# Timetable of the shared layer-norm normalisation for batch 1's attention input and batch 2's first FFN input

A Trainium2 kernel in Tile, reviewed for correctness before it was run.

## The reference

~~~python
import numpy as np
import jax
import jax.numpy as jnp
def _softmax(x, axis=-1):
    return jax.nn.softmax(x, axis=axis)
def _gelu(x):
    return jax.nn.gelu(x, approximate=True)
def _silu(x):
    return jax.nn.silu(x)
def _sigmoid(x):
    return jax.nn.sigmoid(x)
def _layernorm(x, axis=-1, eps=1e-05):
    m = jnp.mean(x, axis=axis, keepdims=True)
    v = jnp.var(x, axis=axis, keepdims=True)
    return (x - m) / jnp.sqrt(v + eps)
def _scatter_add(tgt, idx, src, axis=0):
    return tgt.at[idx].add(src)
def _segment_sum(src, seg, n):
    return jax.ops.segment_sum(src, seg, n)
kernel_name = 'mk_macaron_d1_jaxref_r8_867f2d'
def setup_inputs(seed: int=0):
    np.random.seed(seed)
    _w = jnp.asarray
    def _L0_attn_setup():
        import jax, jax.numpy as jnp
        import numpy as np
        B, L, D = (2, 256, 128)
        H, HD = (16, 64)
        LD = 32
        key = jax.random.key(seed)
        ks = jax.random.split(key, 6)
        s = lambda fan_in: 1.0 / np.sqrt(fan_in)
        x_bld = jax.random.normal(ks[0], (B, L, D), dtype=jnp.float32)
        Wq = jax.random.normal(ks[1], (D, H, HD), dtype=jnp.float32) * s(D)
        Wkv_down = jax.random.normal(ks[2], (D, LD), dtype=jnp.float32) * s(D)
        Wk_up = jax.random.normal(ks[3], (LD, H, HD), dtype=jnp.float32) * s(LD)
        Wv_up = jax.random.normal(ks[4], (LD, H, HD), dtype=jnp.float32) * s(LD)
        Wout = jax.random.normal(ks[5], (H, HD, D), dtype=jnp.float32) * s(H * HD)
        return {'x_bld': x_bld, 'Wq': Wq, 'Wkv_down': Wkv_down, 'Wk_up': Wk_up, 'Wv_up': Wv_up, 'Wout': Wout}
    _L0_attn_in = _L0_attn_setup()
    def _L0_ffn_setup():
        import jax, jax.numpy as jnp
        import numpy as np
        INT4_QMAX = 7.0
        def simulate_quantize_int4(w):
            scale = jnp.max(jnp.abs(w)) / INT4_QMAX
            q = jnp.clip(jnp.round(w / scale), -8.0, 7.0)
            return q * scale
        key = jax.random.key(seed)
        k_x, k_w, k_bias, k_a, k_b = jax.random.split(key, 5)
        d_in, features, rank = (128, 128, 16)
        x = jax.random.normal(k_x, (4, 1024, d_in), dtype=jnp.float32)
        kernel = jax.random.normal(k_w, (d_in, features), dtype=jnp.float32)
        bias = jax.random.normal(k_bias, (features,), dtype=jnp.float32)
        a = jax.random.normal(k_a, (d_in, rank), dtype=jnp.float32) * (1.0 / np.sqrt(d_in))
        b = jax.random.normal(k_b, (rank, features), dtype=jnp.float32) * 0.01
        return {'x': x, 'kernel': kernel, 'bias': bias, 'a': a, 'b': b}
    _L0_ffn_in = _L0_ffn_setup()
    _d = {'L0_attn_x_bld': _L0_attn_in['x_bld'], 'L0_attn_Wq': _L0_attn_in['Wq'], 'L0_attn_Wkv_down': _L0_attn_in['Wkv_down'], 'L0_attn_Wk_up': _L0_attn_in['Wk_up'], 'L0_attn_Wv_up': _L0_attn_in['Wv_up'], 'L0_attn_Wout': _L0_attn_in['Wout'], 'L0_ffn_kernel': _L0_ffn_in['kernel'], 'L0_ffn_bias': _L0_ffn_in['bias'], 'L0_ffn_a': _L0_ffn_in['a'], 'L0_ffn_b': _L0_ffn_in['b']}
    _x0 = _d['L0_attn_x_bld']
    _d['L0_attn_x_bld'] = jax.random.normal(jax.random.fold_in(jax.random.key(seed), 1), (16, 512, 128), dtype=_x0.dtype)
    del _x0
    return _d
def reference(L0_attn_x_bld, L0_attn_Wq, L0_attn_Wkv_down, L0_attn_Wk_up, L0_attn_Wv_up, L0_attn_Wout, L0_ffn_kernel, L0_ffn_bias, L0_ffn_a, L0_ffn_b):
    def _L0_attn_ref(x_bld, Wq, Wkv_down, Wk_up, Wv_up, Wout):
        import jax, jax.numpy as jnp
        import numpy as np
        B, L, D = (2, 256, 128)
        H, HD = (16, 64)
        LD = 32
        q_blhd = jnp.einsum('bld,dhk->blhk', x_bld, Wq)
        latent_bll = jnp.einsum('bld,dc->blc', x_bld, Wkv_down)
        k_blhd = jnp.einsum('blc,chk->blhk', latent_bll, Wk_up)
        v_blhd = jnp.einsum('blc,chk->blhk', latent_bll, Wv_up)
        attn = jnp.einsum('bqhd,bkhd->bhqk', q_blhd, k_blhd) / jnp.sqrt(jnp.asarray(HD, dtype=x_bld.dtype))
        l = x_bld.shape[1]
        mask = (jnp.arange(l)[None, :] <= jnp.arange(l)[:, None])[None, None]
        neg_inf = jnp.finfo(attn.dtype).min
        attn = jax.nn.softmax(jnp.where(mask, attn, neg_inf), axis=-1)
        y_blhd = jnp.einsum('bhqk,bkhd->bqhd', attn, v_blhd)
        return jnp.einsum('bqhd,hdo->bqo', y_blhd, Wout)
    def _L0_ffn_ref(x, kernel, bias, a, b):
        import jax, jax.numpy as jnp
        import numpy as np
        INT4_QMAX = 7.0
        def simulate_quantize_int4(w):
            scale = jnp.max(jnp.abs(w)) / INT4_QMAX
            q = jnp.clip(jnp.round(w / scale), -8.0, 7.0)
            return q * scale
        w = simulate_quantize_int4(kernel)
        y = jnp.einsum('bsd,df->bsf', x, w) + bias
        lora = jnp.einsum('bsr,rf->bsf', jnp.einsum('bsd,dr->bsr', x, a), b)
        return y + lora
    x = L0_attn_x_bld
    x = x + 0.5 * _L0_ffn_ref(_layernorm(x, axis=-1), L0_ffn_kernel, L0_ffn_bias, L0_ffn_a, L0_ffn_b)
    x = x + _L0_attn_ref(_layernorm(x, axis=-1), L0_attn_Wq, L0_attn_Wkv_down, L0_attn_Wk_up, L0_attn_Wv_up, L0_attn_Wout)
    x = x + 0.5 * _L0_ffn_ref(_layernorm(x, axis=-1), L0_ffn_kernel, L0_ffn_bias, L0_ffn_a, L0_ffn_b)
    return x
_drawn_inputs = setup_inputs
def setup_inputs(seed=0):
    import zlib
    import numpy as np
    out = dict(_drawn_inputs(seed))
    spreads = {}
    factors = {'L0_ffn_a': 8.0, 'L0_ffn_b': 8.0}
    for name, (base, spread) in spreads.items():
        noise = np.random.default_rng([zlib.crc32(name.encode()), seed]).standard_normal(out[name].shape)
        drawn = base * np.exp(spread * noise) if base else spread * noise
        out[name] = jnp.asarray(drawn.astype(out[name].dtype))
    for name, factor in factors.items():
        out[name] = (out[name] * factor).astype(out[name].dtype)
    return out
~~~

## The kernel before

This version read memory that it had not written, or went out of bounds:

~~~text
RuntimeError: Attempt to read data for sbuf tensor mv_b1_172 (id: 57) accessed memory that's partially uninitialized
~~~

Parts that the change does not touch are left out, as marked.

~~~python
import math
from collections import deque
from contextlib import ExitStack
import concourse.bass as bass
import concourse.tile as tile
from concourse import bass_isa, mybir
from concourse.bass import ts
from concourse.masks import make_causal_mask, make_identity
from concourse._compat import with_exitstack
F32 = mybir.dt.float32
BF16 = mybir.dt.bfloat16
AF = mybir.ActivationFunctionType
ALU = mybir.AluOpType
AX = mybir.AxisListType
PSUM = bass.MemoryType.PSUM
P = 128
EPS = 1e-5
MASK = -1e30
ROUND = 12582912.0
@with_exitstack
def macaron_kernel(
    ctx: ExitStack,
# ... lines 23 to 34 left out
):
    nc = tc.nc
    B, L, D = x.shape
    LD = wkv.shape[1]
    R = ffn_b.shape[0]
    HD = 64
    H = wq_t.shape[0] // HD
    NT = L // P
    NW = H * HD // P
    HG = P // LD
    NG = H // HG
# ... lines 46 to 48 left out
    const = ctx.enter_context(tc.tile_pool(name="const", bufs=1))
    small = ctx.enter_context(tc.tile_pool(name="small", bufs=6))
    io = ctx.enter_context(tc.tile_pool(name="io", bufs=3))
    act2 = ctx.enter_context(tc.tile_pool(name="act2", bufs=2))
    probs = ctx.enter_context(tc.tile_pool(name="probs", bufs=2))
    dram = ctx.enter_context(tc.tile_pool(name="dram", bufs=4, space=bass.MemoryType.DRAM))
    ps_t = ctx.enter_context(tc.tile_pool(name="ps_t", bufs=4, space=PSUM))
    ps_s = ctx.enter_context(tc.tile_pool(name="ps_s", bufs=2, space=PSUM))
    def bank(name):
        return ps_t.tile([P, 512], F32, tag="tx", name=name)
    def two_banks(name):
        return ps_s.tile([P, 2, 512], F32, tag="sx", name=name)
# ... lines 61 to 65 left out
    def load_x(b):
        x_sb = io.tile([P, NT, D], F32, tag="x", name=f"x_{b}")
        nc.sync.dma_start(x_sb, x[b].rearrange("(t p) d -> p t d", p=P))
        return x_sb
    def load_blocks(src, name):
        z = act2.tile([P, L // LD, LD], F32, tag=f"z_{name[0]}", name=f"z_{name}", bufs=2 if name[0] == "a" else 1)
# ... lines 72 to 77 left out
    w_sb = const.tile([P, D], F32, tag="w_sb", name="w_sb")
    nc.scalar.dma_start(w_sb, ffn_w)
    a_sb = const.tile([R, D], F32, tag="a_sb", name="a_sb")
    nc.scalar.dma_start(a_sb, ffn_a_t)
    b_sb = const.tile([R, D], F32, tag="b_sb", name="b_sb")
    nc.scalar.dma_start(b_sb, ffn_b)
    bias_sb = const.tile([P, D], F32, tag="bias_sb", name="bias_sb")
    nc.scalar.dma_start(bias_sb, ffn_bias.partition_broadcast(P))
    wkv_sb = const.tile([P, LD], F32, tag="wkv_sb", name="wkv_sb")
    nc.scalar.dma_start(wkv_sb, wkv)
    def load_heads(src, n, name):
        t = const.tile([P, NW, n], F32, tag=name, name=name)
# ... lines 90 to 97 left out
    ident = const.tile([P, P], F32, tag="ident", name="ident")
    make_identity(nc, ident)
    ones_f = const.tile([P, P], F32, tag="ones_f", name="ones_f")
    nc.vector.memset(ones_f, 1.0)
    terms = []
    for k in range(2):
        t3 = const.tile([P, NT, P], BF16, tag=f"terms{k}", name=f"terms{k}")
        nc.gpsimd.memset(t3, 0.0)
        terms.append(t3)
    ones_u = const.tile([P, 2, P], BF16, tag="ones_u", name="ones_u")
    eps = const.tile([P, 1], F32, tag="eps", name="eps")
    nc.vector.memset(eps, EPS)
    centre = const.tile([P, P], F32, tag="centre", name="centre")
    nc.gpsimd.tensor_scalar(centre, ident, -1.0 / D, None, ALU.add)
    ident_b = const.tile([P, P], BF16, tag="ident_b", name="ident_b")
    nc.gpsimd.tensor_copy(ident_b, ident)
    eye_b = const.tile([P, LD], BF16, tag="eye_b", name="eye_b")
# ... lines 115 to 117 left out
    eye2_b = const.tile([P, 2, LD], BF16, tag="eye2_b", name="eye2_b")
    for k in range(2):
        nc.gpsimd.tensor_copy(eye2_b[:, k, :], eye_b)
    def picks():
        for u in range(2):
            pick = const.tile([P, 1], F32, tag=f"pick{u}", name=f"pick{u}")
# ... lines 124 to 127 left out
    mask_w = const.tile([P, NT, P], BF16, tag="mask_w", name="mask_w")
# ... lines 129 to 140 left out
    def split(v, n, name):
        c = const.tile([P, n], F32, tag=f"{name}_c", name=f"{name}_c")
        hi = const.tile([P, n], F32, tag=f"{name}_hi", name=f"{name}_hi")
        lo = const.tile([P, n], F32, tag=f"{name}_lo", name=f"{name}_lo")
# ... lines 145 to 149 left out
    def divisor(den, name):
        rden = const.tile([P, 1], F32, tag=f"{name}_r", name=f"{name}_r")
        nc.vector.reciprocal(rden, den)
        nden = const.tile([P, 1], F32, tag=f"{name}_n", name=f"{name}_n")
        nc.vector.tensor_scalar(nden, den, -1.0, None, ALU.mult)
        return (rden, *split(nden, 1, f"{name}_sd"))
    def divide(num, den, n, name):
        rden, d_hi, d_lo = den
        q = const.tile([P, n], F32, tag=f"{name}_q", name=f"{name}_q")
        nc.vector.tensor_scalar(q, num, rden, None, ALU.mult)
        q_hi, q_lo = split(q, n, f"{name}_sq")
        rest = const.tile([P, n], F32, tag=f"{name}_e", name=f"{name}_e")
# ... lines 162 to 167 left out
    seven = const.tile([P, 1], F32, tag="seven", name="seven")
    nc.vector.memset(seven, 7.0)
    seven = divisor(seven, "qs")
    w_eff = const.tile([P, D], F32, tag="w_eff", name="w_eff")
    def largest_of_rows():
        wmax = const.tile([P, 1], F32, tag="wmax", name="wmax")
        nc.vector.tensor_reduce(wmax, w_sb, AX.X, ALU.max, apply_absolute_value=True)
        return wmax
    def largest_weight(wmax):
        tp = take("wmax_t")
        nc.tensor.transpose(tp[:1, :P], wmax, ident)
        top = const.tile([1, 1], F32, tag="wtop", name="wtop")
        nc.vector.tensor_reduce(top, tp[:1, :P], AX.X, ALU.max)
        row = const.tile([1, P], F32, tag="wrow", name="wrow")
# ... lines 182 to 184 left out
        wmax_all = const.tile([P, 1], F32, tag="wmax_all", name="wmax_all")
# ... lines 186 to 194 left out
    w_mid = const.tile([P, D], F32, tag="w_mid", name="w_mid")
# ... lines 196 to 199 left out
    wqk = const.tile([P, NW, 2, LD], F32, tag="wqk", name="wqk")
    wqk_flat = wqk.rearrange("p t r c -> p (t r c)")
    wqk_raw = act2.tile([P, L], F32, tag="osb", name="wqk_raw", bufs=4)[:, : NW * 2 * LD].rearrange(
# ... lines 203 to 221 left out
    wvo = const.tile([P, NG, D], F32, tag="wvo", name="wvo")
# ... lines 223 to 237 left out
    wkv4 = const.tile([P, HG, LD], F32, tag="wkv4", name="wkv4")
# ... lines 239 to 244 left out
    COLUMNS = {"c": 0, "b": NT, "a": 2 * NT}
    def ln_tile(name):
        return {
            "name": name,
            "stats": small.tile([P, 3 * NT, nc.vector.BN_STATS_DIM], F32, tag="stats", name=f"st_{name}", bufs=4),
            "mv": small.tile([P, 3 * NT, 2], F32, tag="mv", name=f"mv_{name}", bufs=4),
            "y": small.tile([P, 3 * NT], F32, tag="y", name=f"y_{name}", bufs=4),
            "e": small.tile([P, 3 * NT], F32, tag="e", name=f"e_{name}", bufs=4),
            "r": small.tile([P, 3 * NT], F32, tag="r", name=f"r_{name}", bufs=4),
# ... lines 254 to 276 left out
    def ln_scale(src, name, ln):
        xn = act2.tile([P, NT, D], F32, tag="xn", name=f"xn_{name}")
# ... lines 279 to 281 left out
    def by_way_of_dram(src, name):
        there = dram.tile([L, D], F32, tag=f"blocks_{name[0]}", name=f"blocks_{name}", bufs=2)
        nc.sync.dma_start(there.rearrange("(t p) d -> p t d", p=P), src)
        return load_blocks(there, name)
    def turn_blocks(z, name, tag):
        xt = act2.tile([P, L], F32, tag=tag, name=f"{tag}_{name}")
        nc.vector.transpose(xt, z.rearrange("p n c -> p (n c)"))
        return xt
    def turn(src, name, tag):
# ... lines 291 to 293 left out
        xt = act2.tile([P, L], F32, tag=tag, name=f"{tag}_{name}")
        nc.scalar.copy(xt, tp[:, :L])
        return xt
    def with_bias(src, name, engine):
        xb = act2.tile([P, NT, D], F32, tag="xb", name=f"xb_{name}")
# ... lines 299 to 305 left out
    def ffn(xt, ln, xb, name, tag, bufs):
# ... lines 307 to 309 left out
        dst = io.tile([P, NT, D], F32, tag=tag, name=f"{tag}_{name}", bufs=bufs)
# ... lines 311 to 329 left out
    def first_front(st):
        la, lb, x_sb, x_t = early["a", 0], early["b", 0], xs.pop(0), st["xt"]
        xb = with_bias(x_sb, "a0", nc.gpsimd)
        x1 = st["x1"] = io.tile([P, NT, D], F32, tag="x1", name="x1_a0", bufs=5)
        xn = act2.tile([P, NT, D], F32, tag="xn", name="xn_b0")
        xnt = act2.tile([P, L], F32, tag="xnt_b", name="xnt_b_b0")
        kt = st["kt"] = act2.tile([P, L], F32, tag="kt", name="kt_0", bufs=3)
        q0 = st["qt", 0] = act2.tile([P, 2, L], F32, tag="qt", name="qt_0_0", bufs=4)
# ... lines 338 to 381 left out
    def queries(b, st, xnt, first):
        for g in range(first, NG):
            mp = take(f"qt_ps_{b}_{g}")
            product(mp, wqk_flat[:, ts(g, P)], xnt)
            if g % 2 == 0:
                st["qt", g] = act2.tile([P, 2, L], F32, tag="qt", name=f"qt_{b}_{g}", bufs=4)
# ... lines 388 to 392 left out
        lat = st["lat"] = act2.tile([P, NT, LD], F32, tag="lat", name=f"lat_{b}", bufs=3)
        nc.vector.tensor_copy(lat, mp)
        yield
    def front(b, st):
# ... lines 397 to 425 left out
        kt = st["kt"] = act2.tile([P, L], F32, tag="kt", name=f"kt_{b}", bufs=3)
# ... lines 427 to 429 left out
    FRONT_STEPS = (-31, -30.5, -28, -21, -19.25, -16, -16, -13, -9, -3.25, -2, -1, 3, 4, 5.75)
    SECOND_STEPS = (-5, -3.25, -2.25, -2, -1, 3, 4, 5.75)
    THIRD_STEPS = (-16, -16, -15, -14, -12.25, -12, -11.5, -9, -5) + FRONT_STEPS[9:]
    FOURTH_STEPS = (-22, -21.5, -20.5, -20) + FRONT_STEPS[4:]
    TAIL_STEPS = (1.75, 2.5, 2.75, 3.5, 7, 7, 7.75)
    NORMALISED_STEPS = (5, 6)
    def tail(b, st, late=False):
        x2 = io.tile([P, NT, D], F32, tag="x2", name=f"x2_{b}")
# ... lines 438 to 467 left out
    STEP = ((0, 0), (1, 0), (2, 0), (1, 1), (0, 1))
    T_BLOCKS = (((0, 0, 512, 0),), ((3, 384, 128, 0), (1, 128, 384, P)))
# ... lines 470 to 513 left out
    def probabilities(st, g, kind):
        if ("pt", kind, g) not in st:
            st["pt", kind, g] = probs.tile(
# ... lines 517 to 528 left out
    def find_maxima(sx, st, g, kind, u, pair):
        if ("nmax", g) not in st:
            st["nmax", g] = small.tile([P, NT, HG, 2], F32, tag="nmax", name=f"nmax_{st['b']}_{g}")
# ... lines 532 to 577 left out
            if t_at:
                exponentials(tt[k], *t_at, *t_kind, k)
        if n % STEPS == STEPS - 1:
            maxima(*s_at)
        if t_at:
            zeros(*t_at, *t_kind)
    def late_burst(t_at, i, apart=True):
        t_kind = STEP[i]
        name = f"tx_late{i}"
        tt = [[bank(name), bank(name)] if apart else two_banks(name), two_banks(name)]
        merge(*(t_parts([tt[k][:, j, :] for j in range(2)] if k or not apart else tt[k], *t_at, *t_kind, k)
                for k in range(2)))
        for k in range(2):
            exponentials(tt[k], *t_at, *t_kind, k)
            if i == 4:
                zeros(*t_at, *t_kind, ts(k, 2))
        if i < 4:
            zeros(*t_at, *t_kind)
    def maxima(st, g):
        t3 = terms[g // 2 % 2].rearrange("p i (h c) -> p (i h) c", c=LD)
        left = st["nmax", g].rearrange("p i h u -> p (i h) u")
        term = [t3[:, :, r : r + 4 : 3] for r in range(3)]
        rests = [small.tile([P, NT * HG, 2], F32, tag=f"rest{r}", name=f"rest{r}_{st['b']}_{g}") for r in range(2)]
        nc.gpsimd.tensor_copy(term[0], left)
        nc.gpsimd.tensor_tensor(rests[0], left, term[0], ALU.subtract)
        nc.gpsimd.tensor_copy(term[1], rests[0])
        nc.gpsimd.tensor_tensor(rests[1], rests[0], term[1], ALU.subtract)
        nc.gpsimd.tensor_copy(term[2], rests[1])
    def maxima_t(st, g):
        tp = take(f"mt_{st['b']}_{g}")
        for i in range(NT):
            product(tp[:, ts(i, P)], terms[g // 2 % 2][:, i, :], ident_b)
        rows = st["rows", g] = act2.tile([P, L], BF16, tag="rows", name=f"rows_{st['b']}_{g}", bufs=2)
        nc.scalar.copy(rows, tp)
    def add_01(st, g, k):
        if k == 0:
            st["b01", g] = probs.tile([P, 3, HG, P], F32, tag="b01", name=f"b01_{st['b']}_{g}")
        flat = [t.rearrange("p b k n -> p (b k n)")[:, ts(k, 6 * P)] for t in (
            st["b01", g], st["pt", 0, g][:, 1:], st["pt", 1, g][:, 1:])]
        nc.gpsimd.tensor_tensor(*flat, ALU.add)
    def add_2(st, g, u):
        b01 = st["b01", g + u][:, 1]
        nc.gpsimd.tensor_tensor(b01, b01, st["pt", 2, g][:, u], ALU.add)
    def add_23(st, g, u):
        both = st["b23", g + u] = probs.tile([P, HG, P], F32, tag="b23", name=f"b23_{st['b']}_{g + u}")
        nc.gpsimd.tensor_tensor(both, st["pt", 2, g][:, 2 + u], st["pt", 1, g + u][:, 0], ALU.add)
    def blocks(dst, w, tile_, start=False):
        for h in range(HG):
            mv = tile_[:, :, h, :]
            nc.tensor.matmul(
                dst[ts(h, LD), :].rearrange("p (b n) -> p b n", n=P), lhsT=w[h] if isinstance(w, list) else w,
                rhs=mv, start=start, stop=True, skip_group_check=True,
            )
    def of_group(st, g, u):
        return st["pt", 2, g].rearrange("p (b u) k n -> p u b k n", u=2)[:, u]
    def values(st, g, u, o_ps=None):
        keep, o_ps = o_ps is not None, o_ps or take(f"o_{st['b']}_{g + u}")
        p0, p1, lat = st["pt", 0, g + u], st["pt", 1, g + u], st["lat"]
        blocks(o_ps, lat[:, 0, :], p0, start=True)
        blocks(o_ps[:, P:], lat[:, 1, :], p1[:, 1:])
        blocks(o_ps[:, 256:], lat[:, 2, :], of_group(st, g, u))
        blocks(o_ps[:, 384:], lat[:, 3, :], p1[:, :1])
        if not keep:
            st["osb", g + u] = act2.tile([P, L], F32, tag="osb", name=f"osb_{st['b']}_{g + u}", bufs=4)
            nc.scalar.copy(st["osb", g + u], o_ps)
    def sum_products(st, g, u, s_ps):
        g1, w = g + u, ones_f[:, :LD]
        blocks(s_ps[:, :P], w, st["pt", 0, g1][:, :1], start=True)
        blocks(s_ps[:, P:], w, st["b01", g1])
        blocks(s_ps[:, 384:], w, st["b23", g1].unsqueeze(1))
    def sums(st, g, u):
        b, g1 = st["b"], g + u
        s_ps = take(f"s_{b}_{g1}")
        sum_products(st, g, u, s_ps)
        ssb = act2.tile([P, L], F32, tag="ssb", name=f"ssb_{b}_{g1}", bufs=3)
        nc.scalar.copy(ssb, s_ps)
        sums_d = dram.tile([HG, L], F32, tag="sums", name=f"sums_{b}_{g1}")
        for h in range(HG):
            nc.sync.dma_start(sums_d[h : h + 1], ssb[h * LD : h * LD + 1, :])
        st["sums", g1] = small.tile([P, HG * L // P], F32, tag="sum", name=f"sum_{b}_{g1}")
        nc.sync.dma_start(st["sums", g1], sums_d.rearrange("h n -> (h n)").rearrange("(p n) -> p n", p=P))
    def late_outputs(st, g, u, half, bank, keys_0):
        p0, p1 = st["pt", 0, g + u], st["pt", 1, g + u]
        if keys_0:
            parts = [(p0[:, 2 * half : 2 * half + 2], 0, 0)]
        elif half == 0:
            parts = [(p1[:, 1:2], 1, P)]
        else:
            parts = [(p1[:, 2:], 1, 0), (of_group(st, g, u), 2, 0), (p1[:, :1], 3, P)]
        for col in (256, 0):
            for n_, (tile_, j, q) in enumerate(parts):
                blocks(bank[:, col + q : col + q + P * tile_.shape[1]], ones_f[:, :LD] if col else st["lat"][:, j, :],
                       tile_, start=not keys_0 and col > 0 and n_ == 0)
    def divided(dst, out_, sums_):
        rec = act2.tile([P, L], F32, tag="ssb", name="late", bufs=3)[:, : dst.shape[1]]
        nc.vector.reciprocal(rec, sums_)
        nc.vector.tensor_tensor(dst, out_, rec, ALU.mult)
    def turned(st):
        if "ot" not in st:
            st["ot"] = act2.tile([P, NG, L], F32, tag="ot", name=f"ot_{st['b']}")
        return st["ot"]
    def reciprocals(st, g):
        rec = small.tile([P, HG * L // P], F32, tag="rec", name=f"rec_{st['b']}_{g}")
        nc.vector.reciprocal(rec, st["sums", g])
        recs = dram.tile([HG, L], F32, tag="recs", name=f"recs_{st['b']}_{g}")
        nc.sync.dma_start(recs.rearrange("h n -> (h n)").rearrange("(p n) -> p n", p=P), rec)
        rb = st["rb", g] = act2.tile([P, L], F32, tag="rb", name=f"rb_{st['b']}_{g}", bufs=3)
        for h in range(HG):
            nc.sync.dma_start(rb[ts(h, LD), :], recs[h : h + 1, :].partition_broadcast(LD))
    def normalise(st, g):
        nc.gpsimd.tensor_tensor(turned(st)[:, g, :], st["osb", g], st["rb", g], ALU.mult)
    def last_tail(st, yp):
        b = st["b"]
        x2 = io.tile([P, NT, D], F32, tag="x2", name=f"x2_{b}")
        ln = ln_tile(f"c{b}")
        tps = [bank(f"tp_c{b}") for _ in range(2)]
        xt = act2.tile([P, NT, P], F32, tag="xt_c", name=f"xt_c_c{b}")
        fp = bank(f"fp_c{b}").rearrange("p (t d) -> p t d", d=D)
        for u in range(2):
            nc.vector.tensor_tensor(
                x2[:, ts(u, 2), :], yp[u][:, : 2 * D].rearrange("p (t d) -> p t d", d=D), st["x1"][:, ts(u, 2), :], ALU.add
            )
            for t in (2 * u, 2 * u + 1):
                nc.tensor.transpose(tps[u][:, ts(t % 2, P)], x2[:, t, :], ident)
            nc.scalar.copy(xt[:, ts(u, 2), :], tps[u][:, : 2 * P].rearrange("p (t n) -> p t n", n=P))
        ln_stats(x2, ln, "c", range(NT))
        ln_rstd(ln, "c")
        xb = act2.tile([P, NT, D], F32, tag="xb", name=f"xb_c{b}")
        nc.vector.tensor_tensor(xb, x2, bias_bc, ALU.add)
        ln_newton(ln, "c")
        x3 = io.tile([P, NT, D], F32, tag="x3", name=f"x3_c{b}")
        for t in range(NT):
            nc.tensor.matmul(fp[:, t, :], lhsT=xt[:, t, :], rhs=w_mid, start=True, stop=True)
        for u in range(2):
            for t in (2 * u, 2 * u + 1):
                nc.vector.scalar_tensor_tensor(
                    x3[:, t, :], fp[:, t, :], rstd(ln, "c", t), xb[:, t, :], ALU.mult, ALU.add
                )
            queue = nc.scalar if u else nc.sync
            queue.dma_start(out[b].rearrange("(t p) d -> p t d", p=P)[:, ts(u, 2), :], x3[:, ts(u, 2), :])
    states = [{"b": b} for b in range(B)]
    groups = [(states[b], g) for b in range(B) for g in range(0, NG, 2)]
    N = len(groups)
    STEPS = len(STEP)
    LAG = STEPS + 1
    early = {("a", 0): ln_tile("a0"), ("b", 0): ln_tile("b0"), ("a", 1): ln_tile("a1"), ("b", 1): ln_tile("b1")}
    early["a", 2] = early["b", 1]
    first, second = first_front(states[0]), front(1, states[1])
    masks()
    wmax = largest_of_rows()
    ln_stats(xs[0], early["a", 0], "a", range(NT))
    ln_rstd(early["a", 0], "a")
    keep_clock(4)
    wmax_all = largest_weight(wmax)
    qscale = divide(wmax_all, seven, 1, "qs")
    ab = bank("ab")
    nc.tensor.matmul(ab[:, :D], lhsT=a_sb, rhs=b_sb, start=True, stop=True)
    states[0]["xt"] = turn(xs[0], "a0", "xt_a")
    query_weights()
    query_weights_out()
    nc.gpsimd.tensor_scalar(bias_sb, bias_sb, 0.5, None, ALU.mult)
    quantised(qscale, ab)
    ln_newton(early["a", 0], "a")
    latent_weights()
    centred_query_weights()
    centred()
    next(first)
    next(first)
    next(second)
    next(second)
    ln_rstd(early["a", 1], "a")
    next(second)
    next(first)
    next(first)
    ln_newton(early["a", 1], "a")
    next(second)
    next(second)
    picks()
    next(second)
    next(second)
    def at(n, lag=0):
        slot = (n - lag) // STEPS
        return groups[slot] if 0 <= slot < N else None
    WINDOW = NG // 2 * STEPS
    todo = {}
    def plan(gen, base, steps):
        for x in steps:
            todo.setdefault(base + x, []).append(gen)
    def parts(when):
        gens = todo.pop(when, ())
        for gen in gens:
            next(gen)
        return bool(gens)
    def second_normalised():
        ln_rstd(early["b", 1], "ba")
        yield
        ln_newton(early["b", 1], "ba")
        yield
    plan(first, 0, (0, 3, 4, 5.75))
    plan(second, WINDOW, SECOND_STEPS)
    plan(second_normalised(), 0, (4, 5))
    for w in range(B):
        plan(normalised(w), w * WINDOW, NORMALISED_STEPS if w else (9, 10))
    for b in range(2, B):
        plan(front(b, states[b]), b * WINDOW, {2: THIRD_STEPS, 3: FOURTH_STEPS}.get(b, FRONT_STEPS))
    for b in range(B - 2):
        plan(tail(b, states[b]), (b + 2) * WINDOW, TAIL_STEPS)
    late_tail = tail(B - 2, states[B - 2], True)
    plan(value_weights(), 0, (12, 13))
    def due(n, k, lag=LAG):
        at_ = at(n, lag + k)
        return at_ if at_ and (n - lag - k) % STEPS == 0 else None
    def turn_maxima(n):
        if due(n, STEPS, 0):
            maxima_t(*due(n, STEPS, 0))
    def ready_work(n):
        if n < N * STEPS and due(n, 10):
            st, g = due(n, 10)
            normalise(st, g + 1)
        for u in range(2):
            if due(n, 2 + 3 * u):
                st, g = due(n, 2 + 3 * u)
                add_01(st, g + u, 0)
                add_01(st, g + u, 1)
            if due(n, 3 + 2 * u):
                add_2(*due(n, 3 + 2 * u), u)
            if due(n, 3 + u):
                add_23(*due(n, 3 + u), u)
    for n in range(N * STEPS):
        parts(n - 0.5)
        ready_work(n)
        burst(n, at(n), at(n, LAG))
        if due(n, 8):
            normalise(*due(n, 8))
        if n >= LAG:
            between.extend((bank, bank, lambda name: two_banks(name)[:, 0, :]))
        parts(n - 0.25)
        for u in range(2):
            if due(n, 3 + 2 * u):
                values(*due(n, 3 + 2 * u), u)
            if due(n, 4 + 2 * u):
                sums(*due(n, 4 + 2 * u), u)
        turn_maxima(n)
        if not parts(n) and n < LAG:
            keep_clock(4)
        for u in range(2):
            if due(n, 6 + 2 * u):
                st, g = due(n, 6 + 2 * u)
                reciprocals(st, g + u)
        between.clear()
    assert not todo
    (st, g), (_, gp), (st_p, g_p) = groups[N - 1], groups[N - 2], groups[N - 3]
    n = N * STEPS
    ready_work(n)
    late_burst((st, gp), 4)
    turn_maxima(n)
    sums(st, gp, 0)
    ready_work(n + 1)
    late_burst((st, g), 0)
    normalise(st_p, g_p + 1)
    values(st, gp, 1)
    late_burst((st, g), 1)
    sums(st, gp, 1)
    next(late_tail)
    ready_work(n + 3)
    late_burst((st, g), 2)
    reciprocals(st, gp)
    next(late_tail)
    next(late_tail)
    ready_work(n + 4)
    late_burst((st, g), 3)
    reciprocals(st, gp + 1)
    next(late_tail)
    o_ps, s_ps = bank("o_late"), bank("s_late")
    values(st, g, 0, o_ps)
    sum_products(st, g, 0, s_ps)
    normalise(st, gp)
    divided(turned(st)[:, g, :], o_ps, s_ps)
    late_burst((st, g), 4, False)
    halves = [bank("o_last"), bank("o_last")]
    for half in (0, 1):
        late_outputs(st, g, 1, half, halves[half], False)
    normalise(st, gp + 1)
    yp = [bank("yp_last"), bank("yp_last")]
    def project(g_, blocks_):
        for t in blocks_:
            product(yp[t // 2][:, ts(t % 2, P)], st["ot"][:, g_, ts(t, P)], wvo[:, g_, :],
                    g_ == 0 and t % 2 == 0, g_ == NG - 1)
    project(0, range(NT))
    for half in (0, 1):
        late_outputs(st, g, 1, half, halves[half], True)
    between.extend(2 * (lambda name: two_banks(name)[:, 0, :],))
    next(late_tail)
    next(late_tail)
    next(late_tail)
    project(1, range(NT))
    project(2, range(NT))
    for half in (0, 1):
        divided(turned(st)[:, g + 1, ts(half, 256)], halves[half][:, :256], halves[half][:, 256:])
    next(late_tail)
    for half in (0, 1):
        project(3, (2 * half, 2 * half + 1))
    last_tail(st, yp)
def kernel(
    L0_attn_x_bld, L0_attn_Wq, L0_attn_Wkv_down, L0_attn_Wk_up, L0_attn_Wv_up, L0_attn_Wout,
    L0_ffn_kernel, L0_ffn_bias, L0_ffn_a, L0_ffn_b,
):
    import numpy as np
    import concourse.bacc as bacc
    from concourse.bass_utils import run_bass_kernel_spmd
    def heads_first(w):
        w = np.asarray(w)
        return w.reshape(w.shape[0], -1).T
    wout = np.asarray(L0_attn_Wout)
    bias = np.asarray(L0_ffn_bias)
    ins = {
        "x": L0_attn_x_bld,
        "wq_t": heads_first(L0_attn_Wq),
        "wkv": L0_attn_Wkv_down,
        "wk_t": heads_first(L0_attn_Wk_up),
        "wv_t": heads_first(L0_attn_Wv_up),
        "wout": wout.reshape(-1, wout.shape[2]),
        "ffn_w": L0_ffn_kernel,
        "ffn_bias": bias.reshape(1, -1),
        "ffn_a_t": np.asarray(L0_ffn_a).T,
        "ffn_b": L0_ffn_b,
    }
    nc = bacc.Bacc("TRN2", target_bir_lowering=False, num_devices=1)
    arrays, args = {}, []
    for name, a in ins.items():
        a = np.ascontiguousarray(a)
        arrays[f"in_{name}_dram"] = a
        args.append(
            nc.dram_tensor(f"in_{name}_dram", a.shape, mybir.dt.from_np(a.dtype), kind="ExternalInput").ap()
        )
    shape = arrays["in_x_dram"].shape
    args.append(nc.dram_tensor("out_0_dram", shape, F32, kind="ExternalOutput").ap())
    with tile.TileContext(nc) as tc:
        macaron_kernel(tc, *args)
    r = run_bass_kernel_spmd(nc, [arrays], core_ids=[0])
    return r.results[0]["out_0_dram"]
~~~

## The change

Batch 1's "b" statistics and batch 2's "a" statistics share one layer-norm tile set (`early["a", 2] = early["b", 1]`), so one pass of `ln_rstd` and one of `ln_newton` over columns "ba" serves both. The change moves the `ln_rstd` half of `second_normalised` from slot 4 to slot 4.75. It then comes after the slot-4 steps of batch 2's front, which supply the "a" columns, while the Newton refinement stays at slot 5.

~~~diff
--- before.py
+++ after.py
@@ -774,9 +774,9 @@
         ln_newton(early["b", 1], "ba")
         yield
     plan(first, 0, (0, 3, 4, 5.75))
     plan(second, WINDOW, SECOND_STEPS)
-    plan(second_normalised(), 0, (4, 5))
+    plan(second_normalised(), 0, (4.75, 5))
     for w in range(B):
         plan(normalised(w), w * WINDOW, NORMALISED_STEPS if w else (9, 10))
     for b in range(2, B):
         plan(front(b, states[b]), b * WINDOW, {2: THIRD_STEPS, 3: FOURTH_STEPS}.get(b, FRONT_STEPS))
~~~

## The check

The check is the build for the chip, then a run in the instruction-level simulator with its race detector on. The run must end, and the outputs must be finite and agree with the reference within bounds. The ways it can end:

A. it passes
B. a data race: two accesses to the same memory (SBUF, PSUM or DRAM) that nothing orders, a PSUM bank conflict among them
C. a semaphore race: a wait that different increments can meet, or an increment or clear that is not ordered with a wait and can change what the wait sees
D. deadlock or hang: instructions wait on each other for ever, whether the build finds the cycle, the simulator stops, or the run times out
E. NaN or inf turns up in an output or on the way
F. wrong values: finite, but they differ from the reference by more than the check allows
G. a read of memory that was never written or still holds another tile's data, or an access out of bounds
H. the build refuses the kernel: no space, an operand or instruction that the hardware rules do not allow, or a check of the builder such as low-precision accumulation
I. the chip stops the program with an error

## The review, before the run

**Slot arithmetic.** HG = 128/32 = 4, NG = 16/4 = 4, STEPS = 5, LAG = 6 and WINDOW = 10. The loop calls `parts(n - 0.5)`, `parts(n - 0.25)` and `parts(n)`. Slot 4.75 is therefore popped in trip n = 5, after `burst(5, ...)` and before `parts(5)`. It is a slot that gets visited, so `assert not todo` still holds. The generator still gets two `next` calls for two yields.

**The reported read of `mv_b1`.** `plan` appends to a list per slot.
- Before the change, slot 4 held `first`, `second_normalised`, then front(2) twice, because `THIRD_STEPS` gives 20-16 = 4 for its first two steps. `ln_rstd(..., "ba")` was traced before batch 2's "a" columns had a writer.
- At 4.75 both front(2) steps come first in program order, so Tile sees a real write-then-read dependency.

**Are the "a" statistics complete after two front steps?** The body of `front` is not shown, but three places agree that they are.
- Batch 1 calls `next(second)` twice and then `ln_rstd(early["a", 1], "a")`.
- Batch 3 takes steps 1 and 2 at 8 and 8.5, `normalised(0)` starts at 9, and step 3 comes only at 9.5.
- Batches from 4 on leave more room.

**Are the "b" statistics of batch 1 complete?** In the steady schedule steps 6 and 7 are at -16 and normalisation is at -15. Batch 1 has run seven steps before the loop. The "c" columns stay unwritten, but "ba" should not name them.

**Consumers of the "a" half.** Batch 2's step 4 is at slot 6 and step 5 at 7.75, both after Newton at 5. This is safe.

**Consumers of the "b" half: the least trusted place.** `SECOND_STEPS` puts batch 1's step 8 at 10-5 = 5. Newton is also at 5. `plan(second, ...)` runs before `plan(second_normalised(), ...)`, so list order traces step 8 first.
- In the other batches step 8 follows Newton by exactly one slot (-14 then -13, 10 then 11, 16 then 17). That looks like `ln_scale` reading `r`.
- If batch 1's step 8 does read `r_b1`, it reads a tile with no earlier write, and the failure is another uninitialised read.
- Against this, the previous version had the same tie and was built and simulated without a builder complaint about a tile read before its first write. Its simulation stopped earlier, at `mv_b1`, so the run itself clears nothing.
- The step may also be split so that the scaling comes at 6.75. The visible code cannot settle this.

**Slots.** `stats`, `mv`, `y`, `e` and `r` have `bufs=4`, for a0, b0, a1 and b1. The next tile set is first written near slot 8, when a0 is long finished. The move does not change the order of first writes within any tag, and the moved step and Newton at slot 5 both still come before that next tile set, so no new slot cycle appears.

**PSUM and `between`.** `ln_rstd` and `ln_newton` appear to work on the small SBUF tiles alone. At n = 5 < LAG, `between` is not extended, and nothing is evidently taken from it. Accumulation groups and bank use are unchanged.

**Warm-up matmuls.** `if not parts(n) and n < LAG: keep_clock(4)` still sees other work in slots 4 and 5, so its behaviour is unchanged.

**Ordering and races.** No manual semaphores are touched. Tile derives the waits from the traced order, and the moved instructions use pool tiles.

**Numerics.** The formula is the same on the same data. With correct order the results do not change.

**Residual risk.** The earlier run stopped near trip 4, so later parts of this timetable have not been shown to work in this version. The visible slots for `normalised(w)`, `THIRD_STEPS` and `FOURTH_STEPS` are consistent.

Chances: A 0.53, B 0.02, C 0.01, D 0.04, E 0.02, F 0.05, G 0.30, H 0.02, I 0.01.

Forecast: A

## The result

The version read memory that it had not written, or went out of bounds.

~~~text
RuntimeError: Attempt to read data for sbuf tensor r_b1_175 (id: 60) accessed memory that's uninitialized
~~~

## The repair

A later version passed the same check. Against the failing version:

~~~diff
--- before.py
+++ after.py
@@ -768,20 +768,20 @@
         for gen in gens:
             next(gen)
         return bool(gens)
     def second_normalised():
         ln_rstd(early["b", 1], "ba")
         yield
         ln_newton(early["b", 1], "ba")
         yield
     plan(first, 0, (0, 3, 4, 5.75))
+    plan(second_normalised(), 0, (4.75, 5))
     plan(second, WINDOW, SECOND_STEPS)
-    plan(second_normalised(), 0, (4.75, 5))
     for w in range(B):
         plan(normalised(w), w * WINDOW, NORMALISED_STEPS if w else (9, 10))
     for b in range(2, B):
         plan(front(b, states[b]), b * WINDOW, {2: THIRD_STEPS, 3: FOURTH_STEPS}.get(b, FRONT_STEPS))
     for b in range(B - 2):
         plan(tail(b, states[b]), (b + 2) * WINDOW, TAIL_STEPS)
     late_tail = tail(B - 2, states[B - 2], True)
     plan(value_weights(), 0, (12, 13))
     def due(n, k, lag=LAG):
~~~

## Why

**The fault.** Slot 5 holds two generator steps, one of which depends on the other, and the list runs them in the wrong order. `plan` appends with `todo.setdefault(base + x, []).append(gen)`, and `parts` runs the list in that order with `for gen in gens: next(gen)`. At equal slots, the order of the `plan` calls is therefore the order of the program.

The slots follow from `WINDOW = NG // 2 * STEPS` = 2 × 5 = 10:

- `plan(second, WINDOW, SECOND_STEPS)` puts batch 1's first remaining step at 10 - 5 = 5. Seven `next(second)` calls precede the loop, so this is step 8.
- `plan(second_normalised(), 0, (4.75, 5))` puts `ln_rstd` at 4.75 and `ln_newton` at 5.
- Batch 2's front, planned later, puts its third step at 20 - 15 = 5.

The list for slot 5 is thus `second`, `second_normalised`, front of batch 2. `ln_rstd` runs alone at 4.75. At 5, `second` goes first and reads `r_b1`, and only then does `ln_newton(early["b", 1], "ba")` run. No instruction before the read in program order had written the bytes that it read. Tile builds its dependencies from the order in which the code issues accesses, so it had no earlier write to make the read wait for. The simulator then stopped on a read of `r_b1_175`, whose accessed memory it called "uninitialized", where the run before had called that of `mv_b1_172` "partially uninitialized".

**Two faults in one schedule.** The earlier message came from slot 4. There `ln_rstd` over "ba" stood ahead of batch 2's first two steps (20 - 16 = 4, twice), so the "a" columns of the shared tile were not yet filled. Moving that step to 4.75 cured this: the message went away, and the passing version keeps 4.75. The tie at slot 5 was already in the earlier version, but that run ended before reaching it.

**The repair.** The calls `plan(second_normalised(), 0, (4.75, 5))` and `plan(second, WINDOW, SECOND_STEPS)` change places. No slot number changes. The only slot both generators use is 5, where the list becomes `second_normalised`, `second`, front of batch 2, so `ln_newton` precedes the read. Batch 2's step follows `second_normalised` in both versions and has no part in the fault. Since this one order is all that differs and the version passes, the reader of `r_b1` is batch 1's step at slot 5. This is a cure: the values now exist before they are used, and the outputs agreed with the reference.

**Not settled.** The bodies of `front`, `ln_rstd` and `ln_newton` are left out above. Which instruction in step 8 reads `r_b1` is therefore not shown; `ln_scale` is a likely place. That `r` is first written in `ln_newton` is inferred from the message and from the effect of the repair.

## On a chip

The output on a chip would probably be wrong too: by the code's order batch 1's step at slot 5 would use whatever bytes lay in the slot of `r_b1`, giving wrong values or NaN with no error to mark it. This rests on the code and on the tool's message; neither version was run on a chip.

## The review in hindsight

The review found the place and the mechanism, listed the exact tie and named the outcome "another uninitialised read", but gave G 0.30 and forecast A.

The step that went wrong is the discount: "the previous version had the same tie and was built and simulated without a builder complaint about a tile read before its first write." This assumes that the build reports such a read. Nothing supported that, and the same version already spoke against it: it built with a read of unfilled `mv_b1` columns, and only the simulator objected. The review itself added that "the run itself clears nothing", yet the argument still weighed for a pass.

The other discount, that "The step may also be split so that the scaling comes at 6.75", had no line behind it. All batches from 2 on are scheduled the other way: step 8 comes one slot after Newton (11 after 10, 17 after 16, and -13 after -14 from batch 4 on). Batches from 1 on share the generator `front`, so batch 1's step 8 very likely does the same work, though the body is not shown. With Newton in the same slot and later in the list, the pattern pointed to G before any run.

The account of the 4.75 move, that it cures the `mv_b1` read, was right.

## What to carry to other kernels

When work is put on a timetable whose slots hold lists, check every tie: within one slot the order of the planning calls decides which step is traced first. Compare the distance from producer to consumer with the instances that keep the regular pattern, and treat an instance with distance zero as suspect. A run that stopped at one uninitialised read does not clear steps traced later, and the two failing versions here show that a build can accept a read of bytes not yet written.
